# A change to a kernel

A Trainium2 kernel in raw Bass. Each change is traced through the code before it is run; then its result is given, and at the end why.

## The inputs

From the reference program:

~~~python
kernel_name = 'mk_recurrent_d1_jaxref_r8_3ea9d3'
~~~

The reference program's inputs, by name, type and shape:

~~~text
L0_attn_x: float32 [4, 512, 128]
L0_attn_Wq: float32 [8, 128, 128]
L0_attn_Wk: float32 [8, 128, 128]
L0_attn_Wv: float32 [8, 128, 128]
L0_ffn_ln_g: float32 [128]
L0_ffn_ln_b: float32 [128]
L0_ffn_w_qkv: float32 [3072, 128]
L0_ffn_w_lo: float32 [128, 1024]
L0_ffn_rt_q: float32 [2, 128]
L0_ffn_rt_kv: float32 [2, 128]
L0_ffn_qnorm_g: float32 [2, 128]
L0_ffn_cnorm_g: float32 [2, 128]
L0_ffn_null_kv: float32 [2, 2, 16, 1, 64]
L0_ffn_w_q: float32 [2, 1024, 128]
L0_ffn_w_kv: float32 [2, 2048, 128]
L0_ffn_w_out: float32 [2, 128, 1024]
~~~

## The kernel

This version passes the check below. Parts that the changes do not touch are left out, as marked.

~~~python
from contextlib import ExitStack
import numpy as np
import concourse.bass as bass
from concourse import mybir
P = 128
B, N, D = 4, 512, 128
BLK = N // P
NB = B * BLK
HA = 8
DH = 64
H = 16
PAIRS = H // 2
W = 64
NW = N // W
ON_ACT = (3, 4)
WQ = NW - 1
G = 2
NQ, NKV = 32, 128
NITER = 20
CTX = N - W
KV_W0 = 2
KV_ROWS = (WQ - KV_W0) * B * G
Q_ROWS = WQ * B * G
Q_AT = 64
NEG = -1.0e30
TAKEN = -3.0e38
EPS = [max(4.0 * 0.7**i, 0.03) for i in range(NITER + 1)]
LOWEST = -87.33655
SCALE = DH**-0.5
UNITS = 4
F32 = mybir.dt.float32
BF16 = mybir.dt.bfloat16
ALU = mybir.AluOpType
ACT = mybir.ActivationFunctionType
AX = mybir.AxisListType
def kv_row(w, g, b):
    return (w - KV_W0) * G * B + g * B + b
def q_row(w, g, b):
    return w * G * B + g * B + b
def shape_constants():
# ... lines 41 to 49 left out
    both = lambda t: np.stack([by_block(t) * f(SCALE), by_block(t)], 2)
# ... lines 51 to 55 left out
    own = late == odd
# ... lines 57 to 74 left out
    c["eps"] = np.tile(np.stack([1.0 / e, e]).astype(f)[None], (P, 1, 1))
    c["iota"] = np.tile(np.arange(1, P + 1, dtype=f), (P, 1))
    h4, qq = np.arange(P) // NQ, np.arange(P) % NQ
# ... lines 78 to 80 left out
CONSTS = ["ident", "causal", "cos", "sin", "window", "rmask", "rinvk", "half", "eps", "iota", "own", "fold"]
def build(nc, dram, out):
    ctx = ExitStack()
    with ctx:
        def sb(name, shape, dt=F32):
            return ctx.enter_context(nc.sbuf_tensor(name, shape, dt))
        def sem(name):
            return ctx.enter_context(nc.semaphore(name))
        x = sb("x", [P, NB, D])
        xhat = sb("xhat", [P, NB, D])
# ... lines 91 to 94 left out
        ident = sb("ident", [P, P])
# ... lines 96 to 106 left out
        iota = sb("iota", [P, P])
        own = sb("own", [P, H])
# ... lines 109 to 117 left out
        NK = sb("NK", [P, G, H])
        NV = sb("NV", [H, G, D])
        gscr = sb("gscr", [P, D])
        RS = sb("RS", [P, CTX])
        RU = sb("RU", [P, CTX])
        RE = sb("RE", [P, CTX])
# ... lines 124 to 131 left out
        kvcol = sb("kvcol", [P, 2, 4])
# ... lines 133 to 136 left out
        EARLY = 14848
        early = sb("early", [P, EARLY])
        STAGE = 13824
        stage = sb("stage", [P, STAGE])
        def part(region, at, shape):
            size = int(np.prod(shape))
            names = "abcd"[:len(shape)]
            v = region[:, at:at + size]
            if len(shape) == 1:
                return v, at + size
            spec = f"p ({' '.join(names)}) -> p {' '.join(names)}"
            return v.rearrange(spec, **{n: s for n, s in zip(names, shape)}), at + size
# ... lines 149 to 204 left out
        assert o <= STAGE, o
        o = 0
        qsel, o = part(early, o, [G, B, 2 * P])
        pC, o = part(early, o, [3, 4, P])
        U, o = part(early, o, [WQ, H, NQ])
        assert o <= dead_in_b - PAIRS * D, o
        OHQ, o = part(early, dead_in_b, [NB, P])
        assert o <= after_b, o
        axC, o = part(early, after_b, [H, WQ, NQ])
        pTC, o = part(early, o, [2, 4 * P])
        assert o <= EARLY, o
        o = 0
        ntmp, o = part(stage, o, [WQ, H])
        oT, o = part(stage, o, [B, BLK, G, W])
        OHS, o = part(stage, o, [2, BLK, P])
        oN, o = part(stage, o, [2, BLK, D])
        sN, o = part(stage, o, [2, BLK, D])
        assert o <= routed_weights, o
        o = routed_weights
        XN, o = part(stage, o, [6, D])
        XT, o = part(stage, o, [2, P])
        OH, o = part(stage, o, [2, 4, P])
        qrep, o = part(stage, o, [WQ, 4, NQ])
        yN, o = part(stage, o, [2, BLK, D])
        eN, o = part(stage, o, [2, BLK, D])
        res, o = part(stage, o, [NB, D])
        assert o <= STAGE, o
        nsC = sb("nsC", [P, WQ * 4])
        nmC = sb("nmC", [P, 3, 4])
        dnC = sb("dnC", [P, 3, 4])
        pnC = sb("pnC", [P, WQ * 4])
        rsC = sb("rsC", [P, 3, 4])
        riC = sb("riC", [P, WQ * 4])
        pnall = sb("pnall", [P, WQ * 4])
        pn16 = sb("pn16", [P, WQ * 4, 4])
        pnT = sb("pnT", [H, WQ * NQ])
        ps = ctx.enter_context(nc.psum_tensor("ps", [P, 8, N], F32))
        s_x = [sem(f"s_x{b}") for b in range(B)]
        s_ident = sem("s_ident")
        s_const = sem("s_const")
# ... lines 245 to 291 left out
        pT_out = sem("pT_out")
        pT_in = sem("pT_in")
        pT_in_v = sem("pT_in_v")
        ax_out = sem("ax_out")
        ax_in = sem("ax_in")
        out_out = sem("out_out")
        loc_in = sem("loc_in")
        code_out = sem("code_out")
        qcode_in = sem("qcode_in")
        ohq_in = sem("ohq_in")
        qsel_out = sem("qsel_out")
        qsel_in = sem("qsel_in")
        rep_in = sem("rep_in")
        oT_zero = sem("oT_zero")
        u_out = sem("u_out")
        u_act = sem("u_act")
        u_dve = sem("u_dve")
        null_out = sem("null_out")
        null_in = sem("null_in")
        oh_in = sem("oh_in")
        gx_out = sem("gx_out")
        xn_in = sem("xn_in")
        xt_out = sem("xt_out")
        xt_in = sem("xt_in")
        csim_out = sem("csim_out")
        cmax_in = sem("cmax_in")
        cexp_in = sem("cexp_in")
        cnorm_in = sem("cnorm_in")
        cpT_out = sem("cpT_out")
        cpT_in = sem("cpT_in")
        cax_out = sem("cax_out")
# ... lines 323 to 336 left out
        N_CONST = len(CONSTS) - 1 + 7
        def at_least(eng, s, n):
            if not isinstance(n, int) or n > 0:
                eng.wait_ge(s, n)
        def sweep(eng, n, body):
            body(0, True, False)
            with eng.Fori(1, n - 1) as i:
                body(i, False, False)
            body(n - 1, False, True)
        def sequences(eng, body):
            body(0, 0, 0, None)
            for g in range(G):
                if g > 0:
                    body(g, 0, g * B, (g - 1, B - 1, g * B - 1))
                with eng.Fori(1, B) as b:
                    body(g, b, b + g * B, (g, b - 1, b + (g * B - 1)))
        LAST = (G - 1, B - 1, G * B - 1)
        A_STEPS = [[(m, m * P, m * P, (m + 1) * P) for m in range(BLK)],
# ... lines 355 to 357 left out
        J_GA, J_WV, J_XNT, J_XLNT, J_END = 0, 2, 4, 8, 12
        STEP_HEADS = NITER // UNITS
        NU = B * PAIRS
        W_NULL, W_W2C = 2 * UNITS, 2 * UNITS + 1
        @block.sync
        def _(sp):
# ... lines 364 to 367 left out
            sp.dma_start(ak[:], dram["Wk"].rearrange("h e d -> e h d")).then_inc(s_wa, 16)
            sp.dma_start(ident[:], dram["ident"]).then_inc(s_ident, 16)
            sp.dma_start(bv, dram["bv"]).then_inc(s_wb, 16)
            sp.dma_start(bo, dram["bo"]).then_inc(s_wb, 16)
# ... lines 372 to 376 left out
            sp.dma_start(cg[:], dram["cg"]).then_inc(s_const, 16)
            sp.dma_start(nkv[:], dram["null"]).then_inc(s_const, 16)
            tiles = [causal, cos, sin, windowf, rmask, rinvk, half, eps, iota, own, fold]
            for name, t in zip(CONSTS[1:], tiles):
# ... lines 381 to 391 left out
        def _(pool):
# ... lines 393 to 411 left out
            pool.drain()
            pool.tensor_copy(identb[:], ident[:]).then_inc(s_rt, 1)
            for i, t in enumerate((nkb, nvb)):
                for hf in range(2):
# ... lines 416 to 425 left out
            def head(h):
                at_least(pool, y_out, 4 * h)
                pool.tensor_copy(gscr[:], GA[:, h, :]).then_inc(g_loaded, 1)
# ... lines 429 to 432 left out
            pool.wait_ge(w_in, W_W2C + 8)
            def add(u):
                pool.wait_ge(roped, u + 1)
                if u >= 2:
                    pool.wait_ge(qkT_out, u - 1)
                    pool.wait_ge(norm_in, 2 * (u - 1))
                pool.tensor_tensor(rot[:, u % 2].rearrange("p a b -> p (a b)"),
                                   r1[:, u % 2].rearrange("p a b c -> p (a b c)"),
                                   r2[:, u % 2].rearrange("p a b c -> p (a b c)"), ALU.add).then_inc(rot_in, 1)
            def shifted(u):
                pool.wait_ge(vB_in, u + 1)
                if u >= 2:
                    pool.wait_ge(ax_out, 2 * (u - 1))
                pool.tensor_copy(vS[0:W, u % 2], vB[0:W, u % 2])
                pool.drain()
                pool.tensor_copy(vS[W:P, u % 2, 1:BLK], vB[W:P, u % 2, 0:BLK - 1]).then_inc(vS_in, 1)
                pool.drain()
            def pick_columns(b):
                if b == 0:
                    pool.wait_ge(qcode_in, 1)
                for j in range(BLK):
                    for g in range(G):
                        r = g * B + b
                        t = pool.tensor_scalar(OHQ[:, b * BLK + j, g * W:(g + 1) * W], iota[:, 0:W],
                                               qcode[:, j, r:r + 1], None, ALU.is_equal)
                t.then_inc(ohq_in, 1)
            pool.wait_ge(pv_done, B)
            pool.memset(vS[W:P, :, 0, :], 0.0).then_inc(vS_zero, 1)
            pool.drain()
            add(0)
            add(1)
            shifted(0)
            for u in range(NU):
                if u + 2 < NU:
                    add(u + 2)
                if u < B:
                    pick_columns(u)
                if u + 1 < NU:
                    shifted(u + 1)
            pool.wait_ge(qsel_in, B)
            def onehots(g, b, it, k):
                at_least(pool, gx_out, it * 6 + k - 1)
                col = (k + 1 - KV_W0) * G * B + g * B
                pool.tensor_copy(kvcol[:, k % 2, :].unsqueeze(2), kvcode[:, :, bass.ds(b + col, 1)])
                pool.drain()
                for c in range((k + 3) // 2):
                    rows = min(P, W * (k + 2) - c * P)
                    if rows < P:
                        pool.drain()
                    t = pool.tensor_scalar(OH[0:rows, k % 2, c, :], iota[0:rows, :], kvcol[0:rows, k % 2, c:c + 1],
                                           None, ALU.is_equal)
                t.then_inc(oh_in, 1)
                if rows < P:
                    pool.drain()
            def sequence(g, b, it, before):
                onehots(g, b, it, 1)
                onehots(g, b, it, 2)
                at_least(pool, null_out, it)
                src = qsel[:, g, bass.ds(b, 1), NQ:].rearrange("p o (w q) -> p (o w) q", q=NQ)
                for r in range(4):
                    c = pool.tensor_copy(qrep[:, :, r, :], src)
                c.then_inc(rep_in, 1)
                for k in range(3, 6):
                    onehots(g, b, it, k)
                    if k == 3 and not before:
                        pool.wait_ge(loc_in, B)
                        pool.memset(oT[:], 0.0).then_inc(oT_zero, 1)
            sequences(pool, sequence)
            for b in range(B):
                pool.wait_ge(y_ready, b + 1)
                pool.wait_ge(ft_in, 3 * b + 3)
                pool.tensor_tensor(sN[:, b % 2].rearrange("p j n -> p (j n)"),
                                   sN[:, b % 2].rearrange("p j n -> p (j n)"),
                                   yN[:, b % 2].rearrange("p j n -> p (j n)"), ALU.mult).then_inc(sy_ready, 1)
        @block.tensor
        def _(pe):
            def bank(i, n=1):
                return ps[:, i] if n == 1 else ps[:, i:i + n]
            def job(k):
                at_least(pe, prep_in, k - 3)
                return bank(4 + k % 4)
            def product(to, j, lhs, rhs):
                for k in range(4):
                    h = 8 * (j // 2) + 2 * k + j % 2
                    rows = slice(DH * (h % 2), DH * (h % 2 + 1))
                    t = pe.matmul(to[:, k * D:(k + 1) * D], lhs[rows, h // 2, :], rhs[rows, h // 2, :],
                                  start=True, stop=True)
                return t
# ... lines 521 to 564 left out
            def a_y(h, b, jobs=0):
                u = 4 * h + b
                pe.wait_ge(g_loaded, h + 1)
                at_least(pe, v_in, u)
                if jobs:
                    pe.wait_ge(w_in, jobs)
                pe.matmul(bank(7), gscr[:], xnT[:, b, :], start=True, stop=True).then_inc(y_out, 1)
            def a_v(h, b):
                u = 4 * h + b
                pe.wait_ge(y_in, u + 1)
                for k in range(BLK):
                    t = pe.matmul(ps[:, 7, k * D:(k + 1) * D], xnT[:, b, k * P:(k + 1) * P],
                                  wvT[:, bass.ds(h, 1), :].rearrange("p o d -> p (o d)"), start=True, stop=True)
                t.then_inc(v_out, 1)
            def a_scores(h, b, s):
                u = 4 * h + b
                if s == 0:
                    pe.wait_ge(y_in, u + 1)
                if s == 0:
                    at_least(pe, diag_in, u)
                else:
                    at_least(pe, relu_in, 2 * u + s - 2)
                for m, at, q0, q1 in A_STEPS[s]:
                    t = pe.matmul(ps[:, 4 + s, at:at + q1 - q0], xnT[:, b, m * P:(m + 1) * P],
                                  yT[:, b % 2, q0:q1], start=True, stop=True)
                t.then_inc(sc_out, 1)
            def a_sums(h, b, s):
                u = 4 * h + b
                if s == 0:
                    pe.wait_ge(v_in, u + 1)
                    pe.wait_ge(diag_in, u + 1)
                else:
                    pe.wait_ge(relu_in, 2 * u + s)
                for m, at, q0, q1 in A_STEPS[s]:
                    t = pe.matmul(ps[:, b, q0:q1], vN[:, b % 2, m, :], simA[:, b % 2, s, at:at + q1 - q0],
                                  start=False, stop=False, skip_group_check=True)
                return t
# ... lines 602 to 620 left out
            def close(b):
                pe.matmul(bank(b), identb[:], zerob[:], start=False, stop=True).then_inc(pv_done, 1)
            def b_project(u):
                b, p = divmod(u, PAIRS)
                if u > 0:
                    pe.wait_ge(roped, u)
                to = ps[:, 0:2].rearrange("p k (a n) -> p (k a) n", a=2)
                for k in range(BLK):
                    t = pe.matmul(to[:, k, :], xlnT[:, b, k * P:(k + 1) * P], wqk[:, p, :],
                                  start=True, stop=True)
                t.then_inc(qk_out, 1)
# ... lines 632 to 677 left out
            rows = slice(Q_AT, Q_AT + Q_ROWS)
            pe.transpose(ps[:, 5, 0:Q_ROWS], qhalf[rows, :], ident[rows, rows]).then_inc(code_out, 1)
            def b_turn(u):
                pe.wait_ge(rot_in, u + 1)
                if u >= 2:
                    pe.wait_ge(pT_in, u - 1)
                    pe.wait_ge(pT_in_v, u - 1)
                for i in range(2):
                    for t4 in range(BLK):
                        t = pe.transpose(ps[:, 2 + i, t4 * P:(t4 + 1) * P], rot[:, u % 2, t4, i * P:(i + 1) * P],
                                         ident[:])
                t.then_inc(qkT_out, 1)
            def b_values(u):
                b, p = divmod(u, PAIRS)
                if u >= 1:
                    pe.wait_ge(vB_in, u)
                if u >= 2:
                    pe.wait_ge(ax_in, u - 1)
                for k in range(BLK):
                    t = pe.matmul(ps[:, 6, k * P:(k + 1) * P], xlnT[:, b, k * P:(k + 1) * P],
                                  wv[:, p, :], start=True, stop=True)
                t.then_inc(vB_out, 1)
# ... lines 700 to 720 left out
            def b_turn_probs(u):
                for h in range(2):
                    pe.wait_ge(norm_in, 2 * u + h + 1)
                    for i in range(BLK):
                        t = pe.transpose(ps[:, 2 + h, i * P:(i + 1) * P], pB[:, u % 2, BLK * h + i, :], ident[:])
                    t.then_inc(pT_out, 1)
            def b_mix(u):
                pe.wait_ge(pT_in, u + 1)
                pe.wait_ge(pT_in_v, u + 1)
                pe.wait_ge(vS_in, u + 1)
                pe.wait_ge(vB_in, min(u + 2, NU))
                for i in range(BLK):
                    for odd in range(2):
# ... lines 734 to 740 left out
            def b_out(u):
                b, p = divmod(u, PAIRS)
                if p == 0 and b > 0:
                    pe.wait_ge(loc_in, b)
                pe.wait_ge(ax_in, u + 1)
                t = pe.matmul(bank(7), bo[:, p, :], axB, start=(p == 0), stop=(p == PAIRS - 1))
                if p == PAIRS - 1:
                    t.then_inc(out_out, 1)
            def pick_queries(b):
                pe.wait_ge(ohq_in, b + 1)
                if b < 2:
                    pe.wait_ge(roped, NU)
                else:
                    pe.wait_ge(qsel_in, b - 1)
                for j in range(BLK):
                    t = pe.matmul(ps[:, b % 2, j * P:(j + 1) * P], xhat[:, b * BLK + j, :],
                                  OHQ[:, b * BLK + j, :], start=True, stop=True)
                t.then_inc(qsel_out, 1)
# ... lines 759 to 779 left out
                if u > 0:
                    b_out(u - 1)
                if u + 1 < NU:
                    b_values(u + 1)
            end = NU - 1
            pe.wait_ge(exp_in, 2 * NU)
            def gather(b, it, k):
                at_least(pe, xt_in, it * 6 + k)
                if k > 0:
                    at_least(pe, oh_in, it * 5 + k)
                n = 1 if k == 0 else (k + 3) // 2
                for c in range(n):
                    rows = P if k == 0 else min(P, W * (k + 2) - c * P)
                    onehot = ident[:] if k == 0 else OH[0:rows, k % 2, c, :]
                    t = pe.matmul(ps[:, 4, 0:D], onehot,
                                  xhat[0:rows, bass.ds(b * BLK + c, 1), :].rearrange("p o d -> p (o d)"),
                                  start=(c == 0), stop=(c == n - 1))
                t.then_inc(gx_out, 1)
            def turn(it, k):
                at_least(pe, xn_in, it * 6 + k + 1)
                pe.transpose(ps[:, 4, P:2 * P], XN[:, k, :], ident[:]).then_inc(xt_out, 1)
            def expand(g, b, it, s):
                if s > 1:
                    at_least(pe, (u_act, u_dve)[s % 2], it * 4 + s // 2)
                elif s == 0:
                    at_least(pe, cout_in, it - 1)
                for i in range(2):
                    t = pe.matmul(ps[:, s % 2, i * WQ * NQ:(i + 1) * WQ * NQ], G2[:, g * H + 2 * s + i, :],
                                  qsel[:, g, bass.ds(b, 1), NQ:].rearrange("p o n -> p (o n)"),
                                  start=True, stop=True)
                t.then_inc(u_out, 1)
            def nulls(g, it):
                at_least(pe, rep_in, it + 1)
                pe.wait_ge(u_dve, it * 4 + 4)
                for w in range(WQ):
                    t = pe.matmul(ps[:, 1, w * H:(w + 1) * H], qrep[:, w].rearrange("p r q -> p (r q)"),
                                  NK[:, g, :], start=True, stop=True)
                t.then_inc(null_out, 1)
            def scores(it, w):
                k, n = max(w - 1, 0), (W if w == 0 else P)
                pe.wait_ge(xt_in, it * 6 + k + 1)
                if w == 0:
                    pe.wait_ge(u_act, it * 4 + 4)
                    pe.wait_ge(u_dve, it * 4 + 4)
                    at_least(pe, cexp_in, it * WQ)
                elif w >= 3:
                    pe.wait_ge(cexp_in, it * WQ + w - 2)
                for hg in range(4):
                    t = pe.matmul(ps[:, 5 + w % 3, hg * P:hg * P + n],
                                  U[:, w, 4 * hg:4 * hg + 4, :].rearrange("p h q -> p (h q)"),
                                  XT[:, k % 2, 0:n], start=True, stop=True)
                t.then_inc(csim_out, 1)
            def turn_probs(it, w):
                pe.wait_ge(cnorm_in, it * WQ + w + 1)
                at_least(pe, cpT_in, it * WQ + w)
                for hg in range(4):
                    t = pe.transpose(ps[:, 3, hg * P:(hg + 1) * P], pC[:, w % 3, hg, :], ident[:])
                t.then_inc(cpT_out, 1)
            def mix(it, w):
                n = W if w == 0 else P
                pe.wait_ge(cpT_in, it * WQ + w + 1)
                at_least(pe, cax_in, it * WQ + w)
                pe.matmul(ps[:, 2, :], XN[0:n, max(w - 1, 0), :], pTC[0:n, w % 2, :],
                          start=True, stop=True).then_inc(cax_out, 1)
            def null_probs(it):
                pe.wait_ge(pn16_in, it + 1)
                for w in range(WQ):
                    t = pe.matmul(ps[0:H, 1, 256 + w * NQ:256 + (w + 1) * NQ],
                                  pn16[:, 4 * w:4 * w + 4, :].rearrange("p a b -> p (a b)"), fold[:],
                                  start=True, stop=True)
                t.then_inc(pnT_out, 1)
            def project(g, it, part):
                if part == 0:
                    pe.wait_ge(cax_in, it * WQ + WQ)
                for h in range(part * H // 2, (part + 1) * H // 2):
                    pe.matmul(ps[:, 0, 0:WQ * NQ], W2C[:, g * H + h, :],
                              axC[:, h].rearrange("p w q -> p (w q)"), start=(h == 0), stop=False)
                if part == 1:
                    pe.wait_ge(pnT_in, it + 1)
                    pe.matmul(ps[:, 0, 0:WQ * NQ], NV[:, g, :], pnT[:], start=False, stop=True).then_inc(cout_out, 1)
            def sequence(g, b, it, before):
                if before:
                    pg, _, pit = before
                gather(b, it, 0)
                if not before:
                    pe.wait_ge(qsel_in, B)
                expand(g, b, it, 0)
                expand(g, b, it, 1)
                if before:
                    turn_probs(pit, 5)
                else:
                    b_turn_probs(end)
                turn(it, 0)
                expand(g, b, it, 2)
                if before:
                    mix(pit, 4)
                expand(g, b, it, 3)
                if before:
                    turn_probs(pit, 6)
                else:
                    b_mix(end)
                expand(g, b, it, 4)
                gather(b, it, 1)
                if before:
                    mix(pit, 5)
                expand(g, b, it, 5)
                turn(it, 1)
                expand(g, b, it, 6)
                expand(g, b, it, 7)
                if before:
                    mix(pit, 6)
                else:
                    b_out(end)
                gather(b, it, 2)
                nulls(g, it)
                scores(it, 0)
                scores(it, 1)
                turn(it, 2)
                if before:
                    project(pg, pit, 0)
                else:
                    pe.wait_ge(loc_in, B)
                scores(it, 2)
                if before:
                    pe.wait_ge(null_in, it + 1)
                    null_probs(pit)
                turn_probs(it, 0)
                if before:
                    project(pg, pit, 1)
                for w in range(WQ - 3):
                    if w + 3 <= 5:
                        gather(b, it, w + 3)
                    scores(it, w + 3)
                    if w + 3 <= 5:
                        turn(it, w + 3)
                    turn_probs(it, w + 1)
                    mix(it, w)
            sequences(pe, sequence)
            def turn_back(b, early=True, late=True):
                at_least(pe, ft_in, 3 * b)
                if early:
                    for j in range(BLK):
                        to = slice(j * P, (j + 1) * P)
                        t = pe.transpose(ps[:, 4, to], OHQ[:, b * BLK + j, :], ident[:])
                    t.then_inc(ft_out, 1)
                    for j in range(BLK):
                        to = slice(j * P, (j + 1) * P)
                        t = pe.transpose(ps[:, 7, to], sT[:, b, to], ident[:])
                    t.then_inc(ft_out, 1)
# ... lines 929 to 933 left out
            def spread(b):
                pe.wait_ge(ft_in, 3 * b + 3)
                at_least(pe, y_ready, b)
                for j in range(BLK):
                    to = slice(j * P, (j + 1) * P)
                    pe.matmul(ps[:, 5, to], OHS[:, b % 2, j, :], oN[:, b % 2, j, :], start=True, stop=False)
                    t = pe.matmul(ps[:, 5, to], loc[:, b, to], ident[:], start=False, stop=True)
                t.then_inc(fin_out, 1)
# ... lines 942 to 961 left out
        def _(act):
# ... lines 963 to 967 left out
            def job(k):
                act.wait_ge(prep_out, k + 1)
                return ps[:, 4 + k % 4, :]
            def evacuate(j0, n, to):
                for j in range(n):
                    act.activation(to[:, 4 * j:4 * j + 4, :], job(j0 + j).rearrange("p (a b) -> p a b", b=D),
                                   ACT.Copy).then_inc(prep_in, 1)
            def by_half(to, j):
                at = 8 * (j // 2) + j % 2
                return to[:, at:at + 7:2, :]
# ... lines 978 to 991 left out
            def descend(i, first=False):
                if not first:
                    act.wait_ge(r_u, i)
                act.activation(RE[:], rmask[:] if first else RU[:], ACT.Exp, scale=eps[:, 0, bass.ds(i, 1)],
                               accum_out=rsum[:])
                act.drain()
                act.activation(rln[:], rsum[:], ACT.Ln, scale=rinvk[:, 0:1]).then_inc(r_l, 1)
            def a_y(h, b):
                act.wait_ge(y_out, 4 * h + b + 1)
                act.activation(yT[:, b % 2, :], ps[:, 7, :], ACT.Copy).then_inc(y_in, 1)
            def a_relu(h, b, s):
                act.wait_ge(sc_out, 3 * (4 * h + b) + s + 1)
                n = (N, 2 * P)[s - 1]
                act.activation(simA[:, b % 2, s, 0:n], ps[:, 4 + s, 0:n], ACT.Relu,
                               scale=1.0 / N).then_inc(relu_in, 1)
            def weights(job):
                act.wait_ge(w_out, job + 1)
                blocks = ps[:, 7, :].rearrange("p (a b) -> p a b", b=D)
                if job == W_NULL:
                    for g in range(G):
                        act.activation(NK[:, g, :], ps[:, 7, g * H:(g + 1) * H], ACT.Copy, scale=qg[:, g:g + 1])
                    t = act.activation(NV[:], ps[0:H, 7, P:P * (1 + G)].rearrange("p (g d) -> p g d", g=G), ACT.Copy)
                else:
                    to, gain, j = (G2, qg, job) if job < W_NULL else (W2C, cg, job - W_W2C)
                    g = j * G // 8
                    t = act.activation(by_half(to, j), blocks, ACT.Copy, scale=gain[:, g:g + 1])
                t.then_inc(w_in, 1)
            a_y(0, 0)
            def head(h, first=False, last=False, steps=False, jobs=None):
                for b in range(UNITS):
                    if not (last and b == UNITS - 1):
# ... lines 1023 to 1042 left out
            def b_turned(u):
                act.wait_ge(qkT_out, u + 1)
                act.activation(qT, ps[:, 2, :], ACT.Copy).then_inc(qT_in, 1)
            def b_exp(u, h):
                act.wait_ge(max_in, 2 * u + h + 1)
                if h == 0 and u >= 2:
                    act.wait_ge(pT_out, 2 * (u - 1))
                for i in range(BLK):
                    at = BLK * h + i
                    t = act.activation(pB[:, u % 2, at, :], ps[:, 4 + h, i * P:(i + 1) * P], ACT.Exp,
                                       bias=nmB[:, u % 2, at:at + 1], accum_out=rsB[:, u % 2, at:at + 1])
                t.then_inc(exp_in, 1)
            def b_probs(u):
                act.wait_ge(pT_out, 2 * u + 1)
                act.activation(pTB[:, 0:BLK], ps[:, 2].rearrange("p (i n) -> p i n", n=P), ACT.Copy).then_inc(pT_in, 1)
            def b_mixed(u):
                act.wait_ge(ax_out, 2 * (u + 1))
                act.activation(axB, ps[:, 6, :], ACT.Copy).then_inc(ax_in, 1)
            def b_valued(u):
                act.wait_ge(vB_out, u + 1)
                act.activation(vB[:, u % 2], ps[:, 6, :].rearrange("p (k d) -> p k d", d=P), ACT.Copy).then_inc(vB_in, 1)
            def b_local(b):
                act.wait_ge(out_out, b + 1)
                act.activation(loc[:, b, :], ps[:, 7, :], ACT.Copy).then_inc(loc_in, 1)
# ... lines 1067 to 1081 left out
            def gathered(it, k):
                act.wait_ge(gx_out, it * 6 + k + 1)
                act.activation(XN[:, k, :], ps[:, 4, 0:D], ACT.Copy).then_inc(xn_in, 1)
            def turned(it, k):
                act.wait_ge(xt_out, it * 6 + k + 1)
                act.activation(XT[:, k % 2, :], ps[:, 4, P:2 * P], ACT.Copy).then_inc(xt_in, 1)
            def expanded(g, it, s):
                act.wait_ge(u_out, it * 8 + s + 1)
                act.activation(U[:, :, 2 * s:2 * s + 2, :].rearrange("p w h q -> p h w q"),
                               ps[:, 0, 0:2 * WQ * NQ].rearrange("p (h w q) -> p h w q", h=2, q=NQ),
                               ACT.Copy, scale=cgs[:, g:g + 1]).then_inc(u_act, 1)
            def probs(it, w):
                n, k = (W if w == 0 else P), w % 3
                act.wait_ge(cmax_in, it * WQ + w + 1)
                for hg in range(4):
                    act.activation(pC[:, k, hg, 0:n], ps[:, 5 + k, hg * P:hg * P + n], ACT.Exp,
                                   bias=nmC[:, k, hg:hg + 1], accum_out=rsC[:, k, hg:hg + 1])
                act.activation(pnC[:, 4 * w:4 * w + 4], dnC[:, k, :], ACT.Exp).then_inc(cexp_in, 1)
            def probs_turned(it, w):
                n = W if w == 0 else P
                act.wait_ge(cpT_out, it * WQ + w + 1)
                at_least(act, cax_out, it * WQ + w - 1)
                act.activation(pTC[0:n, w % 2, :], ps[0:n, 3, :], ACT.Copy).then_inc(cpT_in, 1)
            def mixed(it, w):
                act.wait_ge(cax_out, it * WQ + w + 1)
                act.activation(axC[:, :, w, :], ps[:, 2, :].rearrange("p (h q) -> p h q", q=NQ),
                               ACT.Copy).then_inc(cax_in, 1)
            def projected(g, b, it):
                act.wait_ge(cout_out, it + 1)
                act.activation(oT[:, bass.ds(b, 1), 0, g, NQ:].rearrange("p o s -> p (o s)"), ps[:, 0, 0:NQ], ACT.Copy)
                act.activation(oT[:, bass.ds(b, 1), 1:, g, :].rearrange("p o j s -> p (o j) s"),
                               ps[:, 0, NQ:WQ * NQ].rearrange("p (j s) -> p j s", s=W),
                               ACT.Copy).then_inc(cout_in, 1)
            def sequence(g, b, it, before):
                if before:
                    mixed(before[2], 3)
                gathered(it, 0)
                expanded(g, it, 0)
                if not before:
                    b_probs(end)
                turned(it, 0)
                expanded(g, it, 2)
                if before:
                    mixed(before[2], 4)
                else:
                    b_mixed(end)
                expanded(g, it, 4)
                gathered(it, 1)
                if before:
                    mixed(before[2], 5)
                turned(it, 1)
                expanded(g, it, 6)
                if before:
                    mixed(before[2], 6)
                else:
                    b_local(B - 1)
                gathered(it, 2)
                probs(it, 0)
                turned(it, 2)
                probs(it, 1)
                probs(it, 2)
                if before:
                    projected(*before)
                else:
                    act.wait_ge(oT_zero, 1)
                for w in range(WQ - 3):
                    if w + 3 <= 5:
                        gathered(it, w + 3)
                    if w > 0:
                        mixed(it, w - 1)
                    if w + 3 <= 5:
                        turned(it, w + 3)
                    if w + 1 in ON_ACT:
                        probs_turned(it, w + 1)
                    probs(it, w + 3)
            sequences(act, sequence)
            def turned_back(b, parts=(0, 1, 2)):
                for i in parts:
                    t, k = ((OHS, 4), (sN, 7), (oN, 6))[i]
                    act.wait_ge(ft_out, 3 * b + i + 1)
                    if i == 0:
                        at_least(act, fin_out, b - 1)
                    if i == 1:
                        at_least(act, res_in, b - 1)
                    act.activation(t[:, b % 2], ps[:, k, :].rearrange("p (j n) -> p j n", j=BLK),
                                   ACT.Copy).then_inc(ft_in, 1)
            def exps(b):
                act.wait_ge(y_ready, b + 1)
                at_least(act, res_in, b - 1)
                act.activation(eN[:, b % 2], yN[:, b % 2], ACT.Exp, scale=-1.0).then_inc(e_ready, 1)
# ... lines 1172 to 1188 left out
        def _(dve):
            def rsqrt_step(n0, n1):
                r, v, t = rs3[:, n0:n1], var3[:, n0:n1], tmp3[:, n0:n1]
                dve.tensor_tensor(t, r, r, ALU.mult)
                dve.drain()
                dve.tensor_tensor(t, t, v, ALU.mult)
                dve.drain()
                dve.tensor_scalar(t, t, -0.5, 1.5, ALU.mult, ALU.add)
                dve.drain()
                dve.tensor_tensor(r, r, t, ALU.mult)
                dve.drain()
# ... lines 1200 to 1206 left out
            dve.drain()
            dve.tensor_scalar(var3[:, 0, :], mv[:, :, 1], 1e-5, None, ALU.add).then_inc(s_var, 1)
            dve.wait_ge(s_ln, 1)
            rsqrt_step(0, 1)
# ... lines 1211 to 1219 left out
            dve.tensor_scalar(var3[:, 1, :], tmp3[:, 0, :], 1e-5, None, ALU.add)
            dve.tensor_scalar(var3[:, 2, :], tmp3[:, 0, :], 1e-24 / D, 2.0**40, ALU.max, ALU.mult).then_inc(s_var, 1)
            dve.wait_ge(s_ln, 2)
            rsqrt_step(1, 3)
# ... lines 1224 to 1243 left out
            def new_bound(i):
                dve.wait_ge(r_l, i + 1)
                dve.tensor_scalar(rna[:], rln[:], eps[:, 1, bass.ds(i, 1)], rm[:, 0:1], ALU.mult, ALU.add)
                dve.drain()
            def descend(i):
                new_bound(i - 1)
                dve.tensor_tensor(rm[:], rsmax[:], rna[:], ALU.min)
                dve.drain()
                dve.tensor_scalar(RU[:], RS[:], rna[:, 0:1], rm[:, 0:1], ALU.min, ALU.subtract).then_inc(r_u, 1)
            def pick(rows, n):
                dve.max(rm8[rows, :], RU[rows, 0:n])
                dve.drain()
                dve.match_replace(RU[rows, 0:n], rm8[rows, :], RU[rows, 0:n], TAKEN)
                dve.drain()
            def a_v(h, b):
                dve.wait_ge(v_out, 4 * h + b + 1)
                dve.tensor_copy(vN[:, b % 2], ps[:, 7, :].rearrange("p (k d) -> p k d", d=D)).then_inc(v_in, 1)
            def a_diag(h, b):
                dve.wait_ge(sc_out, 3 * (4 * h + b) + 1)
                blocks = lambda t: t.rearrange("p (m n) -> p m n", n=P)
                dve.scalar_tensor_tensor(out=blocks(simA[:, b % 2, 0, :]), in0=blocks(ps[:, 4, :]), scalar=0.0,
                                         in1=causal[:].unsqueeze(1).broadcast_to([P, BLK, P]),
                                         op0=ALU.max, op1=ALU.mult).then_inc(diag_in, 1)
            a_v(0, 0)
            def exponents():
                new_bound(NITER - 1)
                dve.tensor_scalar(RU[:], RS[:], rna[:, 0:1], 0.0, ALU.subtract, ALU.min)
                dve.drain()
                dve.tensor_scalar(RU[:], RU[:], 1.0 / EPS[NITER], LOWEST, ALU.mult, ALU.max)
                dve.drain()
# ... lines 1274 to 1286 left out
            def sums(b):
                dve.wait_ge(pv_done, b + 1)
                dve.tensor_tensor(sT[:, b, :], ps[:, b, :], xnT[:, b, :], ALU.add).then_inc(sT_in, 1)
            PICK_UNITS = (HA - 1 - STEP_HEADS) * UNITS
            assert NKV // 8 == 2 * PICK_UNITS
# ... lines 1292 to 1316 left out
            def b_rope(u):
# ... lines 1318 to 1327 left out
                dve.tensor_tensor(r2[:, k, :, :, 0:e2], src[:, :, :, e2:DH], table(sin, 0), ALU.mult)
                dve.tensor_tensor(r2[:, k, :, :, e2:DH], src[:, :, :, 0:e2], table(sin, e2), ALU.mult).then_inc(roped, 1)
            def b_kturned(u):
                dve.wait_ge(qkT_out, u + 1)
                dve.tensor_copy(kT, ps[:, 3, :].rearrange("p (i r t) -> p r i t", r=2, t=W)).then_inc(kT_in, 1)
# ... lines 1333 to 1347 left out
            b_kturned(0)
            dve.tensor_scalar(rcount[:], qcode[:], 0.5, None, ALU.is_gt).then_inc(qcode_in, 1)
            dve.drain()
            dve.tensor_tensor(rcnt[:], rcount[:, :, 0:B], rcount[:, :, B:], ALU.add)
# ... lines 1352 to 1355 left out
            def b_max(u):
                for h in range(2):
                    dve.wait_ge(sim_out[h], 2 * (u + 1))
                    dve.tensor_reduce(nmB[:, u % 2, BLK * h:BLK * (h + 1)], ps[:, 4 + h].rearrange("p (i n) -> p i n", n=P),
                                      AX.X, ALU.max, negate=True).then_inc(max_in, 1)
            def b_probs(u):
                dve.wait_ge(pT_out, 2 * u + 2)
                dve.tensor_copy(pTB[:, BLK:], ps[:, 3].rearrange("p (i n) -> p i n", n=P)).then_inc(pT_in_v, 1)
            def b_norm(u, h):
                at = slice(BLK * h, BLK * (h + 1))
                dve.wait_ge(exp_in, 2 * u + h + 1)
                dve.reciprocal(riB[:, at], rsB[:, u % 2, at])
                dve.drain()
                dve.tensor_tensor(pB[:, u % 2, at], pB[:, u % 2, at],
                                  riB[:, at].unsqueeze(2).broadcast_to([P, BLK, P]), ALU.mult).then_inc(norm_in, 1)
            dve.wait_ge(pv_done, B)
            def picked(b):
                dve.wait_ge(qsel_out, b + 1)
                dve.tensor_copy(qsel[:, :, b, :].rearrange("p g (j s) -> p g j s", s=W),
                                ps[:, b % 2, :].rearrange("p (j g s) -> p g j s", g=G, s=W)).then_inc(qsel_in, 1)
# ... lines 1376 to 1384 left out
                    picked(at)
                    picked(at + 1)
                if u + 1 < NU:
                    b_kturned(u + 1)
                b_norm(u, 0)
                b_norm(u, 1)
            dve.memset(pC[:, 0], 0.0)
            def expanded(g, it, s):
                dve.wait_ge(u_out, it * 8 + s + 1)
                dve.tensor_scalar(U[:, :, 2 * s:2 * s + 2, :].rearrange("p w h q -> p h w q"),
                                  ps[:, 1, 0:2 * WQ * NQ].rearrange("p (h w q) -> p h w q", h=2, q=NQ),
                                  cgs[:, g:g + 1], None, ALU.mult).then_inc(u_dve, 1)
            def null_logits(it):
                dve.wait_ge(null_out, it + 1)
                dve.tensor_tensor(ntmp, ps[:, 1, 0:WQ * H].rearrange("p (w h) -> p w h", h=H),
                                  own[:].unsqueeze(1).broadcast_to([P, WQ, H]), ALU.mult)
                dve.drain()
                dve.tensor_reduce(nsC[:], ntmp.rearrange("p w (a b) -> p (w a) b", b=4), AX.X, ALU.add,
                                  negate=True)
                dve.drain()
                dve.tensor_scalar(nsC[:], nsC[:], SCALE, None, ALU.mult).then_inc(null_in, 1)
                dve.drain()
            def maxima(it, w):
                n, k = (W if w == 0 else P), w % 3
                dve.wait_ge(csim_out, it * WQ + w + 1)
                nm = nmC[:, k, :]
                null = nsC[:, 4 * w:4 * w + 4]
                dve.tensor_reduce(nm, ps[:, 5 + k, :].rearrange("p (h n) -> p h n", n=P)[:, :, 0:n], AX.X,
                                  ALU.max, negate=True)
                dve.drain()
                dve.tensor_tensor(nm, nm, null, ALU.min)
                dve.drain()
                dve.tensor_tensor(dnC[:, k, :], nm, null, ALU.subtract).then_inc(cmax_in, 1)
            def norms(it, w):
                n, k = (W if w == 0 else P), w % 3
                dve.wait_ge(cexp_in, it * WQ + w + 1)
                at = slice(4 * w, 4 * w + 4)
                dve.tensor_tensor(riC[:, at], rsC[:, k, :], pnC[:, at], ALU.add)
                dve.drain()
                dve.reciprocal(riC[:, at], riC[:, at])
                dve.drain()
                dve.tensor_tensor(pC[:, k, :, 0:n], pC[:, k, :, 0:n],
                                  riC[:, at].unsqueeze(2).broadcast_to([P, 4, n]), ALU.mult).then_inc(cnorm_in, 1)
            def probs_turned(it, w):
                n = W if w == 0 else P
                dve.wait_ge(cpT_out, it * WQ + w + 1)
                at_least(dve, cax_out, it * WQ + w - 1)
                dve.tensor_copy(pTC[0:n, w % 2, :], ps[0:n, 3, :]).then_inc(cpT_in, 1)
            def spread_null(it):
                dve.drain()
                dve.tensor_tensor(pnall[:], pnC[:], riC[:], ALU.mult)
                dve.drain()
                at_least(dve, pnT_out, it)
                dve.tensor_tensor(pn16[:], pnall[:].unsqueeze(2).broadcast_to([P, WQ * 4, 4]),
                                  own[:, 0:4].unsqueeze(1).broadcast_to([P, WQ * 4, 4]),
                                  ALU.mult).then_inc(pn16_in, 1)
            def null_turned(it):
                dve.wait_ge(pnT_out, it + 1)
                dve.tensor_copy(pnT[:], ps[0:H, 1, 256:256 + WQ * NQ]).then_inc(pnT_in, 1)
            def sequence(g, b, it, before):
                expanded(g, it, 1)
                if not before:
                    b_probs(NU - 1)
                if before:
                    pit = before[2]
                    norms(pit, 6)
                    probs_turned(pit, 5)
                expanded(g, it, 3)
                if before:
                    probs_turned(pit, 6)
                    spread_null(pit)
                expanded(g, it, 5)
                expanded(g, it, 7)
                null_logits(it)
                maxima(it, 0)
                maxima(it, 1)
                norms(it, 0)
                maxima(it, 2)
                if before:
                    null_turned(pit)
                norms(it, 1)
                probs_turned(it, 0)
                for w in range(WQ - 3):
                    maxima(it, w + 3)
                    norms(it, w + 2)
                    if w + 1 not in ON_ACT:
                        probs_turned(it, w + 1)
            sequences(dve, sequence)
            it = LAST[2]
            norms(it, 6)
            probs_turned(it, 5)
            spread_null(it)
            probs_turned(it, 6)
            def mean(b):
                dve.wait_ge(fin_out, b + 1)
                at_least(dve, sy_ready, b - 1)
                dve.tensor_tensor(yN[:, b % 2], ps[:, 5, :].rearrange("p (j n) -> p j n", j=BLK),
                                  rcnt[:, :, b:b + 1].broadcast_to([P, BLK, D]), ALU.mult).then_inc(y_ready, 1)
            mean(0)
            null_turned(it)
            for b in range(B):
                k = b % 2
                dve.wait_ge(e_ready, b + 1)
                dve.tensor_scalar(eN[:, k], eN[:, k], 1.0, None, ALU.add)
                dve.drain()
                dve.reciprocal(eN[:, k], eN[:, k])
# ... lines 1491 to 1496 left out
                dve.tensor_tensor(res[:, b * BLK:(b + 1) * BLK, :], eN[:, k], x[:, b * BLK:(b + 1) * BLK, :],
                                  ALU.add).then_inc(res_in, 1)
                if b + 2 == B:
                    mean(b + 1)
def kernel(L0_attn_x, L0_attn_Wq, L0_attn_Wk, L0_attn_Wv, L0_ffn_ln_g, L0_ffn_ln_b, L0_ffn_w_qkv, L0_ffn_w_lo,
# ... lines 1502 to 1508 left out
    rows = lambda w: w.reshape(PAIRS, P, D).transpose(1, 0, 2)
    grouped = lambda w: w.reshape(G * PAIRS, P, D).transpose(1, 0, 2)
    kv, null = a(L0_ffn_w_kv), a(L0_ffn_null_kv)
# ... lines 1512 to 1526 left out
    dram = {k[3:]: nc.dram_tensor(k, v.shape, mybir.dt.from_np(v.dtype), kind="ExternalInput").ap()
            for k, v in arrays.items()}
    out = nc.dram_tensor("out", (B, N, D), F32, kind="ExternalOutput").ap()
# ... lines 1530 to 1533 left out
~~~

## The check

Each version is built for the chip and then run in the instruction-level simulator with its race detector on. The run must end, and the outputs must be finite and agree with the reference within bounds. A version can fail by a data race, a semaphore race, a deadlock, NaN or inf, wrong values, a read of memory that it has not written, or a refusal by the build. The simulator fills memory that was never written with NaN and refuses most reads of bytes that still belong to an earlier tile.

## Change 1, to the kernel above

~~~diff
--- before.py
+++ after.py
@@ -214,7 +214,6 @@
         pTC, o = part(early, o, [2, 4 * P])
         assert o <= EARLY, o
         o = 0
-        ntmp, o = part(stage, o, [WQ, H])
         oT, o = part(stage, o, [B, BLK, G, W])
         OHS, o = part(stage, o, [2, BLK, P])
         oN, o = part(stage, o, [2, BLK, D])
@@ -224,12 +223,11 @@
         XN, o = part(stage, o, [6, D])
         XT, o = part(stage, o, [2, P])
         OH, o = part(stage, o, [2, 4, P])
-        qrep, o = part(stage, o, [WQ, 4, NQ])
         yN, o = part(stage, o, [2, BLK, D])
         eN, o = part(stage, o, [2, BLK, D])
         res, o = part(stage, o, [NB, D])
         assert o <= STAGE, o
-        nsC = sb("nsC", [P, WQ * 4])
+        nsC = sb("nsC", [P, G, B, WQ + 1, 4])
         nmC = sb("nmC", [P, 3, 4])
         dnC = sb("dnC", [P, 3, 4])
         pnC = sb("pnC", [P, WQ * 4])
@@ -301,13 +299,11 @@
         ohq_in = sem("ohq_in")
         qsel_out = sem("qsel_out")
         qsel_in = sem("qsel_in")
-        rep_in = sem("rep_in")
         oT_zero = sem("oT_zero")
         u_out = sem("u_out")
         u_act = sem("u_act")
         u_dve = sem("u_dve")
         null_out = sem("null_out")
-        null_in = sem("null_in")
         oh_in = sem("oh_in")
         gx_out = sem("gx_out")
         xn_in = sem("xn_in")
@@ -476,22 +472,12 @@
                 pool.tensor_copy(kvcol[:, k % 2, :].unsqueeze(2), kvcode[:, :, bass.ds(b + col, 1)])
                 pool.drain()
                 for c in range((k + 3) // 2):
-                    rows = min(P, W * (k + 2) - c * P)
-                    if rows < P:
-                        pool.drain()
-                    t = pool.tensor_scalar(OH[0:rows, k % 2, c, :], iota[0:rows, :], kvcol[0:rows, k % 2, c:c + 1],
+                    t = pool.tensor_scalar(OH[:, k % 2, c, :], iota[:], kvcol[:, k % 2, c:c + 1],
                                            None, ALU.is_equal)
                 t.then_inc(oh_in, 1)
-                if rows < P:
-                    pool.drain()
             def sequence(g, b, it, before):
                 onehots(g, b, it, 1)
                 onehots(g, b, it, 2)
-                at_least(pool, null_out, it)
-                src = qsel[:, g, bass.ds(b, 1), NQ:].rearrange("p o (w q) -> p (o w) q", q=NQ)
-                for r in range(4):
-                    c = pool.tensor_copy(qrep[:, :, r, :], src)
-                c.then_inc(rep_in, 1)
                 for k in range(3, 6):
                     onehots(g, b, it, k)
                     if k == 3 and not before:
@@ -789,10 +775,9 @@
                     at_least(pe, oh_in, it * 5 + k)
                 n = 1 if k == 0 else (k + 3) // 2
                 for c in range(n):
-                    rows = P if k == 0 else min(P, W * (k + 2) - c * P)
-                    onehot = ident[:] if k == 0 else OH[0:rows, k % 2, c, :]
+                    onehot = ident[:] if k == 0 else OH[:, k % 2, c, :]
                     t = pe.matmul(ps[:, 4, 0:D], onehot,
-                                  xhat[0:rows, bass.ds(b * BLK + c, 1), :].rearrange("p o d -> p (o d)"),
+                                  xhat[:, bass.ds(b * BLK + c, 1), :].rearrange("p o d -> p (o d)"),
                                   start=(c == 0), stop=(c == n - 1))
                 t.then_inc(gx_out, 1)
             def turn(it, k):
@@ -808,12 +793,14 @@
                                   qsel[:, g, bass.ds(b, 1), NQ:].rearrange("p o n -> p (o n)"),
                                   start=True, stop=True)
                 t.then_inc(u_out, 1)
-            def nulls(g, it):
-                at_least(pe, rep_in, it + 1)
-                pe.wait_ge(u_dve, it * 4 + 4)
-                for w in range(WQ):
-                    t = pe.matmul(ps[:, 1, w * H:(w + 1) * H], qrep[:, w].rearrange("p r q -> p (r q)"),
-                                  NK[:, g, :], start=True, stop=True)
+            def nulls():
+                for g in range(G):
+                    for b in range(B):
+                        for hf in range(2):
+                            n = min(P, (WQ - 4 * hf) * NQ)
+                            at = 2 * P + (g * B * 2 + b * 2 + hf) * H
+                            t = pe.matmul(ps[0:n, 4, at:at + H], qsel[:, g, b, NQ + hf * P:NQ + hf * P + n], NK[:, g, :],
+                                          start=True, stop=True)
                 t.then_inc(null_out, 1)
             def scores(it, w):
                 k, n = max(w - 1, 0), (W if w == 0 else P)
@@ -863,6 +850,7 @@
                 gather(b, it, 0)
                 if not before:
                     pe.wait_ge(qsel_in, B)
+                    nulls()
                 expand(g, b, it, 0)
                 expand(g, b, it, 1)
                 if before:
@@ -891,7 +879,6 @@
                 else:
                     b_out(end)
                 gather(b, it, 2)
-                nulls(g, it)
                 scores(it, 0)
                 scores(it, 1)
                 turn(it, 2)
@@ -901,7 +888,6 @@
                     pe.wait_ge(loc_in, B)
                 scores(it, 2)
                 if before:
-                    pe.wait_ge(null_in, it + 1)
                     null_probs(pit)
                 turn_probs(it, 0)
                 if before:
@@ -1394,21 +1380,21 @@
                 dve.tensor_scalar(U[:, :, 2 * s:2 * s + 2, :].rearrange("p w h q -> p h w q"),
                                   ps[:, 1, 0:2 * WQ * NQ].rearrange("p (h w q) -> p h w q", h=2, q=NQ),
                                   cgs[:, g:g + 1], None, ALU.mult).then_inc(u_dve, 1)
-            def null_logits(it):
-                dve.wait_ge(null_out, it + 1)
-                dve.tensor_tensor(ntmp, ps[:, 1, 0:WQ * H].rearrange("p (w h) -> p w h", h=H),
-                                  own[:].unsqueeze(1).broadcast_to([P, WQ, H]), ALU.mult)
-                dve.drain()
-                dve.tensor_reduce(nsC[:], ntmp.rearrange("p w (a b) -> p (w a) b", b=4), AX.X, ALU.add,
-                                  negate=True)
-                dve.drain()
-                dve.tensor_scalar(nsC[:], nsC[:], SCALE, None, ALU.mult).then_inc(null_in, 1)
-                dve.drain()
-            def maxima(it, w):
+            def null_logits():
+                dve.wait_ge(null_out, 1)
+                for wi in range(4):
+                    for h4 in range(4):
+                        pick = 1 if wi < WQ - 4 else 2
+                        got = ps[NQ * wi:NQ * (wi + 1), 4, 2 * P:].rearrange("p (m a b) -> p m a b", a=4, b=4)
+                        to = nsC[NQ * h4:NQ * (h4 + 1)].rearrange("p g b (f w) a -> p (g b f) w a", f=2)
+                        dve.tensor_scalar(to[:, 0:2 * G * B:pick, wi, :], got[:, 0:2 * G * B:pick, :, h4], -SCALE, None,
+                                          ALU.mult)
+                dve.drain()
+            def maxima(g, b, it, w):
                 n, k = (W if w == 0 else P), w % 3
                 dve.wait_ge(csim_out, it * WQ + w + 1)
                 nm = nmC[:, k, :]
-                null = nsC[:, 4 * w:4 * w + 4]
+                null = nsC[:, g, bass.ds(b, 1), w, :].rearrange("p o a -> p (o a)")
                 dve.tensor_reduce(nm, ps[:, 5 + k, :].rearrange("p (h n) -> p h n", n=P)[:, :, 0:n], AX.X,
                                   ALU.max, negate=True)
                 dve.drain()
@@ -1455,17 +1441,18 @@
                     spread_null(pit)
                 expanded(g, it, 5)
                 expanded(g, it, 7)
-                null_logits(it)
-                maxima(it, 0)
-                maxima(it, 1)
+                if not before:
+                    null_logits()
+                maxima(g, b, it, 0)
+                maxima(g, b, it, 1)
                 norms(it, 0)
-                maxima(it, 2)
+                maxima(g, b, it, 2)
                 if before:
                     null_turned(pit)
                 norms(it, 1)
                 probs_turned(it, 0)
                 for w in range(WQ - 3):
-                    maxima(it, w + 3)
+                    maxima(g, b, it, w + 3)
                     norms(it, w + 2)
                     if w + 1 not in ON_ACT:
                         probs_turned(it, w + 1)
~~~

### Trace

1. The diff, in order.
 - `ntmp` and `qrep` leave `stage`, and the tiles after each move down by 112 and 896 floats.
 - `nsC` goes from `[P, 28]` to `[P, G, B, 8, 4]`.
 - `rep_in` and `null_in` go.
 - Pool `onehots` writes all 128 rows of `OH`; its partial-row drains go, as do the `qrep` copies and the `null_out` wait.
 - PE `gather` contracts all 128 rows.
 - PE `nulls()` makes 16 matmuls into bank 4, columns 256 to 511, once, after the first `gather`; the per-sequence call and the `null_in` wait go.
 - DVE `null_logits()` reads bank 4 into `nsC`, once; `maxima` gains `g, b`.

2. Layout of `stage`. `routed_weights` is a fixed offset, so `XN`, `XT` and `OH` keep their addresses, while `yN`, `eN` and `res` move into the bytes of the former `qrep`. Their writers come after `sequences`. `oT` now starts at 0, and its memset still waits `pool.wait_ge(loc_in, B)`. `OHS`, `sN` and `oN` are written only in the tail. The asserts only get looser. `nsC` grows from 112 to 1024 bytes per partition, and the full total cannot be formed from the printed lines. Nothing follows from the move.

3. Semaphores. Are there waiters left on the removed ones? `rep_in` had one wait, in the old `nulls`; `null_in` had one, before `null_probs`. Both are removed. `null_out` now rises once, to 1, and the only waiter is `dve.wait_ge(null_out, 1)`. Pool's `at_least(pool, null_out, it)`, which would have stalled at it=2, is gone too. No count is stranded.

4. `onehots` and `gather` at full height. For k=1, c=1 the rows go from 64 to 128; for k=5, c=3 they go from 64 to 128. Are the extra `kvcol` rows written? The unchanged copy `kvcol[:, k % 2, :] ... kvcode[:, :, bass.ds(b + col, 1)]` already fills 128 rows and all four blocks. `OH[:, k % 2, c, :]` is then written whole before `oh_in`. `xhat` is used whole by gather 0 and `pick_queries`. Whether `kvcode` holds 0 in rows beyond the context is decided in lines left out; `iota` starts at 1, so 0 would match nothing.

5. Pool drains. Each `onehots` still drains after the `kvcol` copy. Rewriting `kvcol[:, k % 2]` follows the reads of two calls earlier, with the drain of the call between them. `OH` reuse is held by `at_least(pool, gx_out, it * 6 + k - 1)`: at k=3, it=0 this is 2, so gather 1 has completed. The removed drains lose nothing here.

6. Shapes in `nulls`. hf=0: n = min(128, 224) = 128, qsel columns 32 to 160. hf=1: n = 96, columns 160 to 256. `at` runs from 256 (g=0, b=0, hf=0) to 256 + 15·16 = 496, ending at 512. Every matmul stays in bank 4, and `start=True` on each is self-contained. The earlier `gather(b, it, 0)` is a one-matmul group, so clearing bits breaks no open sum. `qsel` is guarded by `pe.wait_ge(qsel_in, B)`. `NK` comes from the `weights` job `W_NULL`, long before; its PE wait lies partly in omitted lines.

7. Indices in `null_logits`. `got` takes partitions 32·wi to 32·wi+31 and gives m = g·8 + b·2 + hf and head 4a + b. For wi=3, `pick` is 2, so only hf=0 is read, and partitions 96 to 127 exist only there. `to[..., wi, a]` is window 4f + wi at partitions 32·h4 on. `scores` puts `4 * hg + h4` at partition 32·h4 + q, so a = hg, with the fixed offset h4: consistent. Window 7 of `nsC` is never written, and `maxima` reads w ≤ 6. One PSUM input at fp32 is legal on DVE. The closing `dve.drain()` precedes the first `maxima`. Values are sound.

8. Was the `null_in` wait needed otherwise? It kept the DVE read of bank 1 (columns 0 to 111) away from `null_probs` at columns 256 on. DVE now reads bank 1 last in `expanded(g, it, 7)`, and `scores(it, 0)` waits `u_dve >= it * 4 + 4` before `null_probs` is reached. That removal is covered. It also shows that the two column ranges were disjoint, so the wait served the bank.

9. Bank 4, first trip, it=0. What orders ACT's read against `nulls`? PE runs `gather(b, 0, 0)`, writing `ps[:, 4, 0:D]` and raising `gx_out` to 1. Next is `pe.wait_ge(qsel_in, B)`, a condition met in phase B that says nothing of ACT. Then come 16 matmuls into `ps[0:n, 4, at:at + H]`. ACT runs `act.wait_ge(gx_out, it * 6 + k + 1)`, i.e. 1, then reads `ps[:, 4, 0:D]` and raises `xn_in`. PE waits for `xn_in` first in `turn(it, 0)`, after `nulls`. So the gx_out release starts ACT reading bank 4 just as PE writes the same bank, in all four quadrants. Columns 0 to 127 and 256 to 511 differ, but the Trainium skill's PSUM page says that two engines in one bank and quadrant collide at any address, a TensorE write against a ScalarE read included, and that the hardware does not arbitrate.

10. Could another wait cover it? Before the change, the stages between gather and turn were `expand` into banks 0 and 1, and `turn` waited `xn_in`, `gather(1)` waited `xt_in`: bank 4 was strictly handed back and forth. The new matmuls stand inside that handoff with no wait. Nothing orders them.

11. The second new user: DVE reads `ps[..., 4, 2 * P:]` after `expanded(g, it, 7)`. PE meanwhile does `gather(b, it, 2)`, released by `xt_in` 2, `scores(it, 0)`, and `turn(it, 2)` into bank 4. ACT reads bank 4 in `gathered(it, 2)`. `null_logits` raises no semaphore of its own, so gather 2 and its ACT read are unordered against these 16 DVE reads; the next DVE signal is `cmax_in`, after them. A second conflict on the same bank, later.

12. Later iterations: `nulls` and `null_logits` run at it=0 only, and bank 4 goes back to its handoff. The columns of the null scores are not overwritten before DVE reads them, since gather and turn stay below 256, so the numbers themselves would be right.

13. Weighing. No deadlock, shape or index fault shows. The first fault met is step 9: PE writes to bank 4 beside an ACT read with no ordering, on the first sequence, on every schedule unordered and by timing nearly sure to overlap. The DVE reads of step 11 repeat it. The forecast is a PSUM bank conflict.

Verdict before the run: it fails with a data race (chance of passing: 10 in 100).

### Result

The version failed with a data race.

~~~text
PsumBankConflict: PSUM bank conflict (core 0): Activation READ(ps) and the earlier PE WRITE(ps) both use PSUM bank 4, partitions 0-31, and nothing orders them: the earlier instruction is PE instruction #2687 and engine Activation is only synchronized with PE instructions through #2677.
Prior Instruction I-3843 :  PE Matmult out=[dt.float32@ps_set+2448:[[4096, 96], [1, 16]]] in=[dt.float32@NK_set+16:[[32, 128], [1, 16]], dt.float32@early_set+1184:[[14848, 128], [1, 96]]] start_tensor_calc=True stop_tensor_calc=True tile_size=(128, 128) tile_position=(0, 0) 
Current Instruction I-5869 : ACT Activation wait:S[gx_out]>=1 out=[dt.float32@stage_set+5632:[[13824, 128], [1, 128]]] in=[dt.float32@ps_set+2048:[[4096, 128], [1, 128]], 0, 1, 0] func=ActivationFunctionType.Copy  update:S[xn_in]++1
~~~

## Trying a fix

Step 9 found it: PE #2687 is a 96-row `nulls` matmul in bank 4, beside ACT's `gathered` read after `gx_out` 1; PE is known only through #2677. Bank 1 after `u_dve` 4 avoids both conflicts, step 11's `null_logits` included.

~~~diff
--- before.py
+++ after.py
@@ -795,10 +795,11 @@
                 t.then_inc(u_out, 1)
             def nulls():
+                pe.wait_ge(u_dve, 4)
                 for g in range(G):
                     for b in range(B):
                         for hf in range(2):
                             n = min(P, (WQ - 4 * hf) * NQ)
-                            at = 2 * P + (g * B * 2 + b * 2 + hf) * H
-                            t = pe.matmul(ps[0:n, 4, at:at + H], qsel[:, g, b, NQ + hf * P:NQ + hf * P + n], NK[:, g, :],
+                            at = (g * B * 2 + b * 2 + hf) * H
+                            t = pe.matmul(ps[0:n, 1, at:at + H], qsel[:, g, b, NQ + hf * P:NQ + hf * P + n], NK[:, g, :],
                                           start=True, stop=True)
                 t.then_inc(null_out, 1)
@@ -851,5 +852,4 @@
                 if not before:
                     pe.wait_ge(qsel_in, B)
-                    nulls()
                 expand(g, b, it, 0)
                 expand(g, b, it, 1)
@@ -880,4 +880,6 @@
                     b_out(end)
                 gather(b, it, 2)
+                if not before:
+                    nulls()
                 scores(it, 0)
                 scores(it, 1)
@@ -1386,5 +1388,5 @@
                     for h4 in range(4):
                         pick = 1 if wi < WQ - 4 else 2
-                        got = ps[NQ * wi:NQ * (wi + 1), 4, 2 * P:].rearrange("p (m a b) -> p m a b", a=4, b=4)
+                        got = ps[NQ * wi:NQ * (wi + 1), 1, 0:2 * P].rearrange("p (m a b) -> p m a b", a=4, b=4)
                         to = nsC[NQ * h4:NQ * (h4 + 1)].rearrange("p g b (f w) a -> p (g b f) w a", f=2)
                         dve.tensor_scalar(to[:, 0:2 * G * B:pick, wi, :], got[:, 0:2 * G * B:pick, :, h4], -SCALE, None,
~~~

At `u_dve` 4 DVE has left bank 1, which ACT never reads in this phase; `null_out` hands it to `null_logits`, and `cnorm_in` returns it before the next sequence's `expand`. The 256 columns fit. `expand(…, 7)` precedes the wait, so no deadlock arises. The remaining risk is a fault hidden behind the first: full-height `onehots`, whose `kvcol` reuse `gx_out` orders, the strided `null_logits` copies, or moved `stage` tiles resting on left-out lines. Chance of passing: 84 in 100.

The patched version passed the check.

The run confirms that `nulls` and `null_logits` in bank 1 pass on the first try; the patched version was not run on a chip. No run tested the moved call and the new `pe.wait_ge(u_dve, 4)` apart. The patch cures the fault and keeps the change's single pass. It gives up issuing `nulls` before `expand`; the wait repeats what `scores(it, 0)` asks for next.

## Why change 1 failed

The deciding rule, in the message and on the Trainium skill's PSUM page, is bank and quadrant, not address. The passing kernel's `nulls` used bank 1 behind `pe.wait_ge(u_dve, it * 4 + 4)`, so bank 4 stayed with the handoff of `gx_out`, `xn_in`, `xt_out` and `xt_in`. A chip would be harmed when the accesses overlap: that page reports `PSUM_COLLISION` and wrong data for the reader.

The trace in hindsight. Step 9 decided it, naming the very pair. Step 2 is false where "`yN`, `eN` and `res` move into the bytes of the former `qrep`": that tile held 7·4·32 = 896 floats and `yN` alone takes 2·4·128 = 1024, so `eN` and `res` begin beyond it. Step 10 is false in that the stages between "were `expand` into banks 0 and 1": before `turn(it, 0)` stands also `b_turn_probs(end)`, into banks 2 and 3, or in later sequences `turn_probs(pit, 5)`, into bank 3. Neither touches the cause.

Step 5 is false where "Rewriting `kvcol[:, k % 2]` follows the reads of two calls earlier": k=5 and the next sequence's k=1 are consecutive calls on slot 1, and the drain that stood between them is gone. What holds that pair is `at_least(pool, gx_out, it * 6 + k - 1)`, since gather 5 waits for `oh_in`; the patched version has the same code. Step 8's "reads bank 1 last in `expanded(g, it, 7)`" holds only up to `null_probs`: `null_turned(pit)` reads that bank afterwards, behind `pnT_out`.

Step 4 on `kvcode` and step 6 on `NK` leaned on left-out lines. Step 12's "so the numbers themselves would be right" is false for a chip on which the accesses overlap: disjoint columns do not protect a read that collides. Step 13's "nearly sure to overlap" is a timing guess, not run. Step 11's second conflict was not the one reported; the patched version lacks it, since DVE reads bank 1 between `null_out` and the `cnorm_in` counts that PE waits for before it writes that bank again.

To carry over. When accesses are moved into spare columns of a PSUM bank that another engine also uses, check that waits order the two engines' accesses, directly or through a chain of other waits, wherever both touch the same quadrant, because disjoint columns of one bank and quadrant still conflict.
